# Scratch setup for the routed FFN payload buffer and the normalised-feature table in a fused GNN and expert FFN kernel

A Trainium2 kernel in raw Bass, reviewed for correctness before it was run.

## The reference

~~~python
import numpy as np
import jax
import jax.numpy as jnp
def _softmax(x, axis=-1):
    return jax.nn.softmax(x, axis=axis)
def _gelu(x):
    return jax.nn.gelu(x, approximate=True)
def _silu(x):
    return jax.nn.silu(x)
def _sigmoid(x):
    return jax.nn.sigmoid(x)
def _layernorm(x, axis=-1, eps=1e-05):
    m = jnp.mean(x, axis=axis, keepdims=True)
    v = jnp.var(x, axis=axis, keepdims=True)
    return (x - m) / jnp.sqrt(v + eps)
def _scatter_add(tgt, idx, src, axis=0):
    return tgt.at[idx].add(src)
def _segment_sum(src, seg, n):
    return jax.ops.segment_sum(src, seg, n)
kernel_name = 'mk_gnn_ffn_d1_gnn_r8_481e9d'
def setup_inputs(seed: int=0):
    np.random.seed(seed)
    _w = jnp.asarray
    def _rec_inputs():
        import jax
        import jax.numpy as jnp
        _gk = jax.random.key(seed)
        x = -0.0002117 + 1 * jax.random.normal(jax.random.fold_in(_gk, 1), (12500, 256), jnp.float32)
        src = jax.random.randint(jax.random.fold_in(_gk, 2), (200000,), 0, 12500, jnp.int32)
        dst = jnp.minimum((12500 * jax.random.uniform(jax.random.fold_in(_gk, 3), (200000,)) ** 2.0).astype(jnp.int32), 99999)
        _o = jnp.argsort(dst, stable=True)
        src = src[_o]
        dst = dst[_o]
        edge_weight = jax.random.uniform(jax.random.fold_in(_gk, 12), (200000,), jnp.float32, 0.0, 1)
        return (x, src, dst, edge_weight)
    x, src, dst, edge_weight = _rec_inputs()
    def _L0_gnn_setup():
        import jax, jax.numpy as jnp
        import numpy as np
        N_NODES = 12500
        N_EDGES = 400000
        NFEAT = 256
        NHID = 256
        def _gcn_layer(x, W, b, edge_weight, edge_src, edge_dst):
            support = x @ W
            msgs = support[edge_src] * edge_weight[:, None]
            agg = jax.ops.segment_sum(msgs, edge_dst, num_segments=N_NODES)
            return agg + b
        key = jax.random.key(seed)
        ks = jax.random.split(key, 8)
        x = jax.random.normal(ks[0], (N_NODES, NFEAT), dtype=jnp.float32)
        W1 = jax.random.normal(ks[1], (NFEAT, NHID), dtype=jnp.float32) / np.sqrt(NFEAT)
        b1 = jax.random.normal(ks[2], (NHID,), dtype=jnp.float32) * 0.01
        W2 = jax.random.normal(ks[3], (NHID, NHID), dtype=jnp.float32) / np.sqrt(NHID)
        b2 = jax.random.normal(ks[4], (NHID,), dtype=jnp.float32) * 0.01
        edge_weight = jax.random.uniform(ks[5], (N_EDGES,), dtype=jnp.float32)
        edge_src = jax.random.randint(ks[6], (N_EDGES,), 0, N_NODES, dtype=jnp.int32)
        edge_dst = jax.random.randint(ks[7], (N_EDGES,), 0, N_NODES, dtype=jnp.int32)
        return {'x': x, 'W1': W1, 'b1': b1, 'W2': W2, 'b2': b2, 'edge_weight': edge_weight, 'edge_src': edge_src, 'edge_dst': edge_dst}
    _L0_gnn_all = _L0_gnn_setup()
    _L0_gnn_in = {k: v for k, v in _L0_gnn_all.items() if k in ('W1', 'b1', 'W2', 'b2')}
    del _L0_gnn_all
    def _L0_ffn_setup():
        import jax, jax.numpy as jnp
        import numpy as np
        C = 256
        HID = 1024
        E = 8
        TEMP = 1.0
        key = jax.random.key(seed)
        ks = jax.random.split(key, 7)
        x = jax.random.normal(ks[0], (8, 2048, C), dtype=jnp.float32)
        W1 = jax.random.normal(ks[1], (C, HID), dtype=jnp.float32) * 0.02
        b1 = jnp.zeros((HID,), dtype=jnp.float32)
        Wg = jax.random.normal(ks[2], (HID, E), dtype=jnp.float32) * 0.02
        bg = jnp.zeros((E,), dtype=jnp.float32)
        Wd = jax.random.normal(ks[3], (E, HID, C), dtype=jnp.float32) * 0.02
        bd = jnp.zeros((E, C), dtype=jnp.float32)
        return {'x': x, 'W1': W1, 'b1': b1, 'Wg': Wg, 'bg': bg, 'Wd': Wd, 'bd': bd}
    _L0_ffn_all = _L0_ffn_setup()
    _L0_ffn_in = {k: v for k, v in _L0_ffn_all.items() if k in ('W1', 'b1', 'Wg', 'bg', 'Wd', 'bd')}
    del _L0_ffn_all
    return {'x': x, 'src': src, 'dst': dst, 'edge_weight': edge_weight, 'L0_gnn_W1': _L0_gnn_in['W1'], 'L0_gnn_b1': _L0_gnn_in['b1'], 'L0_gnn_W2': _L0_gnn_in['W2'], 'L0_gnn_b2': _L0_gnn_in['b2'], 'L0_ffn_W1': _L0_ffn_in['W1'], 'L0_ffn_b1': _L0_ffn_in['b1'], 'L0_ffn_Wg': _L0_ffn_in['Wg'], 'L0_ffn_bg': _L0_ffn_in['bg'], 'L0_ffn_Wd': _L0_ffn_in['Wd'], 'L0_ffn_bd': _L0_ffn_in['bd']}
def reference(x, src, dst, edge_weight, L0_gnn_W1, L0_gnn_b1, L0_gnn_W2, L0_gnn_b2, L0_ffn_W1, L0_ffn_b1, L0_ffn_Wg, L0_ffn_bg, L0_ffn_Wd, L0_ffn_bd):
    import jax
    import jax.numpy as jnp
    def _L0_gnn_ref(x, W1, b1, W2, b2, edge_weight, edge_src, edge_dst):
        import jax, jax.numpy as jnp
        import numpy as np
        N_NODES = 12500
        N_EDGES = 400000
        NFEAT = 256
        NHID = 256
        def _gcn_layer(x, W, b, edge_weight, edge_src, edge_dst):
            support = x @ W
            msgs = support[edge_src] * edge_weight[:, None]
            agg = jax.ops.segment_sum(msgs, edge_dst, num_segments=N_NODES)
            return agg + b
        h = jax.nn.elu(_gcn_layer(x, W1, b1, edge_weight, edge_src, edge_dst))
        h = jax.nn.elu(_gcn_layer(h, W2, b2, edge_weight, edge_src, edge_dst))
        return h
    def _L0_ffn_ref(x, W1, b1, Wg, bg, Wd, bd):
        import jax, jax.numpy as jnp
        import numpy as np
        C = 256
        HID = 1024
        E = 8
        TEMP = 1.0
        orig_shape = x.shape
        xf = x.reshape(-1, orig_shape[-1])
        H = jax.nn.gelu(xf @ W1 + b1, approximate=False)
        probs = jax.nn.softmax((H @ Wg + bg) / TEMP, axis=-1)
        assign = jnp.argmax(probs, axis=-1)
        out = jnp.zeros_like(xf)
        for e in range(Wd.shape[0]):
            y = H @ Wd[e] + bd[e]
            sel = (assign == e)[:, None]
            out = out + jnp.where(sel, probs[:, e:e + 1] * y, 0.0)
        return out.reshape(orig_shape)
    x = x + _L0_gnn_ref(_layernorm(x, axis=-1), L0_gnn_W1, L0_gnn_b1, L0_gnn_W2, L0_gnn_b2, edge_weight, src, dst)
    x = x + _L0_ffn_ref(_layernorm(x, axis=-1)[None], L0_ffn_W1, L0_ffn_b1, L0_ffn_Wg, L0_ffn_bg, L0_ffn_Wd, L0_ffn_bd)[0]
    return x
_drawn_inputs = setup_inputs
def setup_inputs(seed=0):
    import zlib
    import numpy as np
    out = dict(_drawn_inputs(seed))
    spreads = {'L0_ffn_b1': (0.0, 0.8), 'L0_ffn_bg': (0.0, 0.8), 'L0_ffn_bd': (0.0, 0.8)}
    factors = {'L0_gnn_b1': 5.487, 'L0_gnn_b2': 8.0, 'L0_ffn_W1': 8.0, 'L0_ffn_Wg': 8.0, 'L0_ffn_Wd': 8.0}
    for name, (base, spread) in spreads.items():
        noise = np.random.default_rng([zlib.crc32(name.encode()), seed]).standard_normal(out[name].shape)
        drawn = base * np.exp(spread * noise) if base else spread * noise
        out[name] = jnp.asarray(drawn.astype(out[name].dtype))
    for name, factor in factors.items():
        out[name] = (out[name] * factor).astype(out[name].dtype)
    return out
~~~

## The kernel before

This version read memory that it had not written, or went out of bounds:

~~~text
RuntimeError: Attempt to read data for sbuf tensor pay (id: 38) accessed memory that's partially uninitialized
~~~

Parts that the change does not touch are left out, as marked.

~~~python
import concourse.bass as bass
from concourse import mybir
from contextlib import ExitStack
P = 128
def bass_gnn_then_routed_ffn(
    nc: bass.Bass,
    x: bass.AP,
    src: bass.AP,
    dst: bass.AP,
    edge_weight: bass.AP,
    gnn_W1: bass.AP,
    gnn_b1: bass.AP,
    gnn_W2: bass.AP,
    gnn_b2: bass.AP,
    ffn_W1: bass.AP,
    ffn_b1: bass.AP,
    ffn_Wg: bass.AP,
    ffn_bg: bass.AP,
    ffn_Wd: bass.AP,
    ffn_bd: bass.AP,
    out: bass.AP,
):
    f32, i32 = mybir.dt.float32, mybir.dt.int32
    ALU, ACT, AX = mybir.AluOpType, mybir.ActivationFunctionType, mybir.AxisListType
    N, C = x.shape
    E = dst.shape[0]
    HID = ffn_W1.shape[1]
    NX = ffn_Wg.shape[1]
    KC = C // P
    KH = HID // P
    T = 4
    GE = T * P
    W = 96
    SLOTS = 4
    ITERS = -(-E // (GE * SLOTS))
    NG = ITERS * SLOTS
    NB = -(-N // P)
    NPAD = NB * P
    AGG = NPAD + W
    GCH = -(-NG // P)
    TBL = NG + 8
    FULL_ROWS = E // GE
    LAST_EDGES = E - FULL_ROWS * GE
    BODY = (GCH - 1) * P
    TAILG = NG - BODY
    PAY = HID + C + 8
    PROB = HID + C
    REG = NPAD + HID
    NT = NB + NX - 1
    NTP = 112
    FAR = float(1 << 22)
    EPS = 1e-5
    KWIN = (N - 1) // W
    assert NX * NPAD < (1 << 22) and REG >= (NT + 1) * P - 0 and TAILG <= 32
    xn_d = nc.dram_tensor("xn_scratch", [NPAD, C], f32, kind="Internal").ap()
    h1_d = nc.dram_tensor("h1_scratch", [NPAD, C], f32, kind="Internal").ap()
    pay_d = nc.dram_tensor("pay_scratch", [NPAD, PAY], f32, kind="Internal").ap()
    list_d = nc.dram_tensor("list_scratch", [NX * REG, 1], i32, kind="Internal").ap()
    gtab_d = nc.dram_tensor("group_scratch", [2, GCH * P], i32, kind="Internal").ap()
    ctx = ExitStack()
    with ctx:
        def sb(name, shape, dt=f32):
            return ctx.enter_context(nc.sbuf_tensor(name, shape, dt))
        def ps(name, shape):
            return ctx.enter_context(nc.psum_tensor(name, shape, f32))
        def sem(name):
            return ctx.enter_context(nc.semaphore(name))
        aggT = sb("aggT", [P, KC, AGG])
        rows = sb("rows", [P, SLOTS, T, C])
        tdst = sb("tdst", [P, T, TBL])
        twgt = sb("twgt", [P, T, TBL])
        tsrc = sb("tsrc", [P, T, TBL])
        idx = sb("idx", [P, SLOTS, T], i32)
        S = sb("S", [P, 2, T, W])
        Sov = sb("Sov", [P, T, W])
        cur = sb("cur", [P, T])
        woff = sb("woff", [P, KWIN + 1])
        regs = sb("regs", [1, NG, 4], i32)
        wg1 = sb("wg1", [P, KC, C])
        wg2 = sb("wg2", [P, KC, C])
        w1 = sb("w1", [P, KC, HID])
        wgate = sb("wgate", [P, KH, NX])
        b1col = sb("b1col", [P, KH])
        brow = sb("brow", [1, 2 * C + NX])
        ident = sb("ident", [P, P])
        ones = sb("ones", [P, P])
        before = sb("before", [P, P])
        iota_w = sb("iota_w", [P, W])
        stats = sb("stats", [P, T, 6])
        mv = sb("mv", [P, T, 2])
        std = sb("std", [P, T])
        rstd = sb("rstd", [P, T])
        nmr = sb("nmr", [P, T])
        stage = sb("stage", [P, 2, KC, P])
        zmin = sb("zmin", [P, 2, C])
        zexp = sb("zexp", [P, 2, C])
        hsum = sb("hsum", [P, 2, C])
        hout = sb("hout", [P, 2, C])
        HT = sb("HT", [P, 2, KH, P])
        pay = sb("pay", [P, 2, PAY])
        xb = rows[:, 0, :, :]
        xnT = rows[:, 1, :, :].rearrange("p t c -> p (t c)")[:, 0:2 * C].rearrange("p (b k n) -> p b k n", b=2, k=KC)
        xn2 = rows[:, 2, :, :]
        hid = sb("hid", [P, KH, P])
        small = sb("small", [P, 16, NX])
        node = sb("node", [P, 2])
        off = sb("off", [P, NX])
        lane = sb("lane", [P, 2])
        col = sb("col", [P, 16])
        place = sb("place", [P, 2], i32)
        nodeid = sb("nodeid", [P, 2], i32)
        prefer = sb("prefer", [P, NX])
        tnum = sb("tnum", [1, NTP])
        fill = sb("fill", [P, NX * REG // P], i32)
        flat = aggT[:, :, :].rearrange("p k n -> p (k n)")
        RW = GCH * GE
        rdst_i = flat[:, 0:RW].bitcast(i32).rearrange("p (c e) -> p c e", c=GCH)
        rsrc_i = flat[:, RW:2 * RW].bitcast(i32).rearrange("p (c e) -> p c e", c=GCH)
        rwgt = flat[:, 2 * RW:3 * RW].rearrange("p (c e) -> p c e", c=GCH)
        rdst = flat[:, 3 * RW:4 * RW].rearrange("p (c e) -> p c e", c=GCH)
        rsrc = flat[:, 4 * RW:5 * RW].rearrange("p (c e) -> p c e", c=GCH)
        rrel = flat[:, 5 * RW:6 * RW].rearrange("p (c e) -> p c e", c=GCH)
        g0 = 6 * RW
        def gvec(n, dt=f32):
            v = flat[:, g0 + n * GCH:g0 + (n + 1) * GCH]
            return v if dt is f32 else v.bitcast(dt)
        def grow(n, dt=f32):
            v = pay[0:1, :, :].rearrange("o b f -> o (b f)")[:, n * GCH * P:(n + 1) * GCH * P]
            return v if dt is f32 else v.bitcast(dt)
        wdk = flat[:, 0:NX * KH * C].rearrange("p (k xc) -> p k xc", k=KH)
        o1 = NX * KH * C
        bd = flat[0:1, o1:o1 + NX * C]
        o2 = o1 + NX * C
        pay2 = flat[:, o2:o2 + 2 * PAY].rearrange("p (b f) -> p b f", b=2)
        o3 = o2 + 2 * PAY
        obuf = flat[:, o3:o3 + 2 * C].rearrange("p (b c) -> p b c", b=2)
        ids = idx[:, 0, 0:2]
        etab = regs[0:1, :, :].rearrange("o g r -> o (g r)")[:, 0:2 * NTP].rearrange("o (r t) -> o r t", r=2)
        erow = hid[0:1, :, :].rearrange("o k n -> o (k n)")[:, 0:8 * NTP].rearrange("o (r t) -> o r t", r=8)
        assert o3 + 2 * C <= KC * AGG and g0 + 8 * GCH <= KC * AGG and 5 * GCH * P <= 2 * PAY
        pA = ps("pA", [P, 2, 512])
        pB = ps("pB", [P, 1024])
        pC = ps("pC", [P, 1024])
        pD = ps("pD", [P, 512])
        pE = ps("pE", [P, 512])
        block = ctx.enter_context(nc.Block())
        s_held = {e.engine: sem(f"held_{n}") for n, e in
                  (("sync", nc.sync), ("pool", nc.gpsimd), ("dve", nc.vector))}
        s_const = sem("constants_ready")
        s_rows_clear = sem("edge_rows_padded")
        s_rows = sem("edge_rows_loaded")
        s_w = sem("weights_loaded")
        s_tchain = sem("dve_table_step")
        s_float = sem("edge_rows_float")
        s_tT = sem("table_transposed")
        s_tcopied = sem("table_copied")
        s_gvec = sem("group_vectors_ready")
        s_gst = sem("group_vectors_stored")
        s_gld = sem("group_rows_loaded")
        s_regs = sem("register_table_ready")
        s_tbl_clear = sem("tables_cleared")
        s_xin = [sem(f"x_loaded_{i}") for i in range(SLOTS)]
        s_xst = [sem(f"xn_stored_{i}") for i in range(SLOTS)]
        s_xtail = sem("x_tail")
        s_ln = sem("dve_layernorm_step")
        s_var = sem("variance_ready")
        s_std = sem("std_ready")
        s_nmr = sem("layernorm_scales_ready")
        s_nd = sem("normalised_by_dve")
        s_na = sem("normalised_by_act")
        s_aggclear = [sem(f"aggT_cleared_{l}") for l in range(2)]
        s_idx = [sem(f"indices_staged_{l}") for l in range(2)]
        s_gath = [[sem(f"rows_gathered_{l}_{i}") for i in range(SLOTS)] for l in range(2)]
        s_S = [sem(f"S_ready_{l}") for l in range(2)]
        s_mm = [sem(f"group_multiplied_{l}") for l in range(2)]
        s_add = [sem(f"group_added_{l}") for l in range(2)]
        s_ovS = [sem(f"overflow_S_ready_{l}") for l in range(2)]
        s_ovmm = [sem(f"overflow_multiplied_{l}") for l in range(2)]
        s_ovadd = [sem(f"overflow_added_{l}") for l in range(2)]
        s_ovc = [sem(f"overflow_window_moved_{l}") for l in range(2)]
        s_stage = [sem(f"block_staged_{l}") for l in range(2)]
        s_z = [sem(f"Z_ready_{l}") for l in range(2)]
        s_zmin = [sem(f"Z_min_ready_{l}") for l in range(2)]
        s_zexp = [sem(f"Z_exp_ready_{l}") for l in range(2)]
        s_hsum = [sem(f"elu_sum_ready_{l}") for l in range(2)]
        s_hout = sem("h1_ready")
        s_h1st = [sem(f"h1_stored_{i}") for i in range(2)]
        s_fill = sem("lists_filled")
        s_xb = [sem(f"x_block_loaded_{i}") for i in range(2)]
        s_node = sem("node_numbers_ready")
        s_blk = sem("dve_block_step")
        s_var2 = sem("block_variance_ready")
        s_std2 = sem("block_std_ready")
        s_xn2 = sem("block_normalised")
        s_xT = sem("block_transposed")
        s_xTc = sem("block_transpose_copied")
        s_hT = sem("hidden_ready")
        s_hb = sem("hidden_biased")
        s_gelu = sem("hidden_activated")
        s_log = sem("logits_ready")
        s_hback = sem("hidden_transposed_back")
        s_payh = sem("payload_hidden_ready")
        s_nmx = sem("negated_max_ready")
        s_gexp = sem("gate_exp_ready")
        s_oh = sem("choice_ready")
        s_rank = sem("ranks_ready")
        s_place = sem("places_ready")
        s_pay = [sem(f"payload_stored_{i}") for i in range(2)]
        s_list = [sem(f"list_scattered_{i}") for i in range(2)]
        s_wd = sem("expert_weights_loaded")
        s_et = sem("dve_expert_table_step")
        s_etr = sem("expert_table_ready")
        s_ids = [sem(f"ids_loaded_{i}") for i in range(2)]
        s_pg = [sem(f"payload_gathered_{i}") for i in range(2)]
        s_eT = sem("expert_tile_transposed")
# ... lines 216 to 245 left out
        LNC = NB // T
        LNI = LNC // SLOTS
        LTAIL = NB - LNC * T
        LAST = N - (NB - 1) * P
        assert LNC == LNI * SLOTS and LTAIL == 2
        @block.sync
        def _(sp):
# ... lines 253 to 263 left out
            def xn_chunk(c):
                return xn_d[bass.ds(c * (T * P), T * P), :].rearrange("(t p) f -> p t f", p=P)
            for c in range(SLOTS - 1):
                sp.dma_start(rows[:, c, :, :], x_chunk(c)).then_inc(s_xin[c], 16)
# ... lines 268 to 294 left out
            sp.wait_ge(s_na, LNC + 1)
            sp.dma_start(xn_d[LNC * T * P:(NB - 1) * P, :], rows[:, SLOTS - 1, 0, :]).then_inc(s_xst[SLOTS - 1], 16)
            sp.dma_start(xn_d[(NB - 1) * P:N, :], rows[0:LAST, SLOTS - 1, 1, :]).then_inc(s_xst[SLOTS - 1], 16)
            sp.wait_ge(s_const, 10)
            sp.dma_start(list_d.rearrange("(p n) a -> p (n a)", p=P), fill[:, :]).then_inc(s_fill, 16)
# ... lines 300 to 307 left out
            def store_payload(b, b2):
                hold(sp, s_payh, 2 * b + 2)
                sp.wait_ge(s_place, b + 1)
                sp.dma_start(pay_d[bass.ds(b * P, P), :], pay[:, b2, :]).then_inc(s_pay[b2], 16)
            load_x(0, 0)
            load_x(1, 1)
# ... lines 314 to 343 left out
        def _(pool):
# ... lines 345 to 366 left out
            pool.iota(tnum[:, :], [[1, NTP]], base=0, channel_multiplier=0,
                      allow_small_or_imprecise_dtypes=True).then_inc(s_const, 1)
            for layer, table in ((0, xn_d), (1, h1_d)):
                if layer == 0:
                    pool.wait_ge(s_tcopied, 3 * GCH)
# ... lines 372 to 419 left out
        def _(act):
# ... lines 421 to 438 left out
            for i in runs(act, LNI):
                for s in range(SLOTS):
                    ln(SLOTS * i + s, s, T)
            ln(LNC, SLOTS - 1, LTAIL)
            for layer in range(2):
                def stage_idx(g, s):
                    act.activation(idx[:, s, :], tsrc[:, :, bass.ds(g, 1)].rearrange("p t g -> p (t g)"),
                                   ACT.Copy).then_inc(s_idx[layer], 1)
                for s in range(SLOTS):
                    if layer:
                        act.wait_ge(s_gath[0][s], 16 * T * ITERS)
                    stage_idx(s, s)
                with act.Fori(0, ITERS - 1) as i:
                    for s in range(SLOTS):
                        act.wait_ge(s_gath[layer][s], 16 * T * (i + 1))
                        stage_idx(SLOTS * i + SLOTS + s, s)
                act.wait_ge(s_add[layer], NG)
                def elu(b, b2):
                    act.wait_ge(s_zmin[layer], b + 1)
                    act.activation(zexp[:, b2, :], zmin[:, b2, :], ACT.Exp).then_inc(s_zexp[layer], 1)
                def put_stage(b, b2):
                    need(act, s_z[layer], b - 1)
                    act.activation(stage[:, b2, :, :], aggT[:, :, bass.ds(b * P, P)], ACT.Copy)\
                       .then_inc(s_stage[layer], 1)
                def h1(i, b, b2):
                    act.wait_ge(s_hsum[layer], b + 1)
                    need(act, s_h1st[b2], 16 * i)
                    act.activation(hout[:, b2, :], hsum[:, b2, :], ACT.Copy, bias=-1.0).then_inc(s_hout, 1)
                if layer == 0:
                    put_stage(0, 0)
                    for i in runs(act, NB // 2):
                        for b2 in range(2):
                            b = 2 * i + b2
                            if not isinstance(i, int) or b + 1 < NB:
                                put_stage(b + 1, 1 - b2)
                            elu(b, b2)
                            h1(i, b, b2)
                else:
                    for i in runs(act, NB // 2):
                        for b2 in range(2):
                            b = 2 * i + b2
                            put_stage(b, b2)
                            elu(b, b2)
                            act.wait_ge(s_var2, b + 1)
                            act.activation(col[:, 8:9], col[:, 1:2], ACT.Sqrt, bias=eps_col).then_inc(s_std2, 1)
                            act.wait_ge(s_hb, b + 1)
                            act.activation(HT[:, b2, :, :], hid[:, :, :], ACT.Gelu).then_inc(s_gelu, 1)
                            act.wait_ge(s_nmx, b + 1)
                            act.activation(small[:, 0, :], pE[:, 0:NX], ACT.Exp, bias=col[:, 3:4],
                                           accum_out=col[:, 4:5]).then_inc(s_gexp, 1)
                            act.wait_ge(s_hback, b + 1)
                            need(act, s_pay[b2], 16 * i)
                            act.activation(pay[:, b2, 0:HID // 2], pC[:, 0:HID // 2], ACT.Copy).then_inc(s_payh, 1)
            with act.Fori(0, NTP // 2) as i:
                for b2 in range(2):
                    t = 2 * i + b2
                    act.wait_ge(s_eT, t + 1)
                    act.activation(HT[:, b2, 0:KH // 2, :], pB[:, 0:512].rearrange("p (k n) -> p k n", k=KH // 2),
                                   ACT.Copy).then_inc(s_eTa, 1)
        @block.vector
        def _(dve):
            v = nc.vector
            lnc = Steps(dve, s_ln)
            lnc.then(v.memset(col[:, 15:16], EPS))
            tc = Steps(dve, s_tchain)
            dve.wait_ge(s_rows, 9 * 16)
            parts = ((P, slice(0, GCH - 1)), (TAILG, slice(GCH - 1, GCH)))
            for n, c in parts:
                v.tensor_copy(rsrc[0:n, c, :], rsrc_i[0:n, c, :]).then_inc(s_float, 1)
                tc.then(v.tensor_copy(rdst[0:n, c, :], rdst_i[0:n, c, :]))
            LO, HI, D, Q = gvec(0), gvec(1), gvec(2), gvec(3)
            LOi, Di, Qi, NVi = gvec(4, i32), gvec(5, i32), gvec(6, i32), gvec(7, i32)
            tc.then(v.memset(flat[:, g0:g0 + 2 * GCH], 0.0))
            for n, c in parts:
                v.tensor_reduce(LO[0:n, c], rdst[0:n, c, :], axis=AX.X, op=ALU.min)
                tc.then(v.tensor_reduce(HI[0:n, c], rdst[0:n, c, :], axis=AX.X, op=ALU.max))
            for c in range(GCH):
                n = P if c < GCH - 1 else TAILG
                v.tensor_scalar(rrel[0:n, c, :], rdst[0:n, c, :], LO[0:n, c:c + 1], None, ALU.subtract)\
                 .then_inc(s_float, 1)
            assert W == 96
            tc.then(v.tensor_tensor(D, HI, LO, ALU.subtract))
            tc.then(v.tensor_copy(Di, D))
            tc.then(v.tensor_scalar(Qi, Di, 5, None, ALU.arith_shift_right))
            tc.then(v.tensor_copy(Q, Qi))
            tc.then(v.tensor_scalar(D, Q, 21846.0, None, ALU.mult))
            tc.then(v.tensor_copy(Di, D))
            tc.then(v.tensor_scalar(NVi, Di, 16, None, ALU.arith_shift_right))
            v.tensor_copy(LOi, LO).then_inc(s_gvec, 1)
            def ln(c, s, n, first=False):
                for t in range(n):
                    last = v.bn_stats(stats[:, t, :], rows[:, s, t, :])
                lnc.then(last, own=True)
                for t in range(n):
                    last = v.bn_aggr(mv[:, t, :], stats[:, t, :])
                last.then_inc(s_var, 1)
                dve.wait_ge(s_std, c + 1)
                need(dve, s_na, c)
                lnc.then(v.reciprocal(rstd[:, 0:n], std[:, 0:n]))
                v.scalar_tensor_tensor(out=nmr[:, 0:n], in0=mv[:, 0:n, 0], scalar=-1.0, in1=rstd[:, 0:n],
                                       op0=ALU.mult, op1=ALU.mult).then_inc(s_nmr, 1)
                for t in range(n // 2):
                    last = v.tensor_scalar(rows[:, s, t, :], rows[:, s, t, :], mv[:, t, 0:1], rstd[:, t:t + 1],
                                           ALU.subtract, ALU.mult)
                last.then_inc(s_nd, 1)
            def ln_base(i):
                lnc.base, lnc.n = 1 + 2 * SLOTS * i, 0
            for i in runs(dve, LNI):
                ln_base(i)
                for s in range(SLOTS):
                    dve.wait_ge(s_xin[s], 16 * (i + 1))
                    ln(SLOTS * i + s, s, T)
            lnc.base, lnc.n = 1 + 2 * LNC, 0
            dve.wait_ge(s_xtail, 32)
            ln(LNC, SLOTS - 1, LTAIL)
            dve.wait_ge(s_gld, 32)
            NVr, LOr, NVf, INC, STA = grow(0, i32), grow(1, i32), grow(2), grow(3), grow(4)
            tc.then(v.tensor_copy(NVf, NVr))
            tc.then(v.tensor_tensor_scan(INC, NVf, NVf, 0.0, ALU.add, ALU.bypass))
            tc.then(v.tensor_tensor(STA, INC, NVf, ALU.subtract))
            for r, frm in ((0, STA), (1, INC), (2, LOr), (3, LOr)):
                last = v.tensor_copy(regs[0:1, :, r], frm[:, 0:NG])
            last.then_inc(s_regs, 1)
            def build_S(layer, g, half):
                need(dve, s_mm[layer], g - 1)
                for t in range(T):
                    last = v.tensor_scalar(S[:, half, t, :], iota_w[:, :], tdst[:, t, bass.ds(g, 1)],
                                           twgt[:, t, bass.ds(g, 1)], ALU.is_equal, ALU.mult)
                last.then_inc(s_S[layer], 1)
            def add_group(layer, g, half):
                ws = dve.value_load(regs[0:1, bass.ds(g, 1), 0], min_val=0, max_val=NG * P)
                we = dve.value_load(regs[0:1, bass.ds(g, 1), 1], min_val=0, max_val=NG * P)
                base = dve.value_load(regs[0:1, bass.ds(g, 1), 2], min_val=0, max_val=N - 1)
                hold(dve, s_add[layer], g)
                with dve.If(ws < we):
                    with dve.Fori(ws, we) as w:
                        k = within(w - ws + 1, 1, KWIN)
                        v.tensor_scalar(cur[:, :], tdst[:, :, bass.ds(g, 1)].rearrange("p t g -> p (t g)"),
                                        woff[:, bass.ds(k, 1)], None, ALU.subtract).then_inc(s_ovc[layer], 1)
                        dve.wait_ge(s_ovc[layer], w + 1)
                        for t in range(T):
                            last = v.tensor_scalar(Sov[:, t, :], iota_w[:, :], cur[:, t:t + 1],
                                                   twgt[:, t, bass.ds(g, 1)], ALU.is_equal, ALU.mult)
                        last.then_inc(s_ovS[layer], 1)
                        dve.wait_ge(s_ovmm[layer], w + 1)
                        at = within(base + k * W, 0, N - 1)
                        far = aggT[:, :, bass.ds(at, W)]
                        v.tensor_tensor(far, far, pB[:, 0:KC * W].rearrange("p (k n) -> p k n", k=KC), ALU.add)\
                         .then_inc(s_ovadd[layer], 1)
                        hold(dve, s_ovadd[layer], w + 1)
                dve.wait_ge(s_mm[layer], g + 1)
                to = aggT[:, :, bass.ds(base, W)]
                v.tensor_tensor(to, to, pA[:, half, 0:KC * W].rearrange("p (k n) -> p k n", k=KC), ALU.add)\
                 .then_inc(s_add[layer], 1)
            bc0 = Steps(dve, s_node)
            dve.wait_ge(s_const, 10)
            dve.wait_ge(s_tcopied, 3 * GCH)
            dve.wait_ge(s_tbl_clear, 3)
            dve.wait_ge(s_regs, 1)
            bc0.then(v.tensor_copy(node[:, :], lane[:, :]))
            for layer in range(2):
                dve.wait_ge(s_aggclear[layer], 1)
                build_S(layer, 0, 0)
                for i in runs(dve, ITERS):
                    for s in range(SLOTS):
                        g = SLOTS * i + s
                        if not isinstance(i, int) or g + 1 < NG:
                            build_S(layer, g + 1, (s + 1) % 2)
                        add_group(layer, g, s % 2)
                def elu_sum(b, b2):
                    dve.wait_ge(s_z[layer], b + 1)
                    need(dve, s_zexp[layer], b - 1)
                    v.tensor_scalar(zmin[:, b2, :], pA[:, b2, 0:C], 0.0, None, ALU.min).then_inc(s_zmin[layer], 1)
                    dve.wait_ge(s_zexp[layer], b + 1)
                    return v.scalar_tensor_tensor(out=hsum[:, b2, :], in0=pA[:, b2, 0:C], scalar=0.0,
                                                  in1=zexp[:, b2, :], op0=ALU.max, op1=ALU.add)
                if layer == 0:
                    for i in runs(dve, NB // 2):
                        for b2 in range(2):
                            b = 2 * i + b2
                            need(dve, s_hout, b - 1)
                            elu_sum(b, b2).then_inc(s_hsum[layer], 1)
            def x1_part(i, b, b2):
                elu_sum(b, b2).then_inc(s_hsum[1], 1)
                dve.wait_ge(s_hsum[1], b + 1)
                dve.wait_ge(s_xb[b2], 16 * (i + 1))
                need(dve, s_pay[b2], 16 * i)
                x1 = pay[:, b2, HID:HID + C]
                bc.then(v.scalar_tensor_tensor(out=x1, in0=hsum[:, b2, :], scalar=-1.0, in1=xb[:, b2, :],
                                               op0=ALU.add, op1=ALU.add))
                bc.then(v.bn_stats(stats[:, 0, :], x1), own=True)
                v.bn_aggr(col[:, 0:2], stats[:, 0, :]).then_inc(s_var2, 1)
                dve.wait_ge(s_std2, b + 1)
                bc.then(v.reciprocal(col[:, 2:3], col[:, 8:9]))
                need(dve, s_xT, b - 1)
                v.tensor_scalar(xn2[:, b2, :], x1, col[:, 0:1], col[:, 2:3], ALU.subtract, ALU.mult)\
                 .then_inc(s_xn2, 1)
                dve.wait_ge(s_xT, b + 1)
                v.tensor_copy(xnT[:, b2, :, :], pD[:, 0:C].rearrange("p (k n) -> p k n", k=KC)).then_inc(s_xTc, 1)
            def hidden_part(b):
                dve.wait_ge(s_hT, b + 1)
                need(dve, s_gelu, b)
                v.tensor_tensor(hid[:, :, :], pB[:, :].rearrange("p (k n) -> p k n", k=KH),
                                b1col[:, :].unsqueeze(2).to_broadcast([P, KH, P]), ALU.add).then_inc(s_hb, 1)
            def gate_part(i, b, b2):
                dve.wait_ge(s_log, b + 1)
                bc.then(v.tensor_reduce(col[:, 5:6], pE[:, 0:NX], axis=AX.X, op=ALU.max))
                v.tensor_scalar(col[:, 3:4], col[:, 5:6], -1.0, None, ALU.mult).then_inc(s_nmx, 1)
                dve.wait_ge(s_hback, b + 1)
                v.tensor_copy(pay[:, b2, HID // 2:HID], pC[:, HID // 2:HID]).then_inc(s_payh, 1)
                dve.wait_ge(s_gexp, b + 1)
                e, sc, oh, a, oa = (small[:, n, :] for n in range(5))
                v.tensor_reduce(col[:, 6:7], e, axis=AX.X, op=ALU.max)
                bc.then(v.reciprocal(col[:, 7:8], col[:, 4:5]))
                v.tensor_scalar(pay[:, b2, PROB:PROB + 1], col[:, 6:7], col[:, 7:8], None, ALU.mult)
                bc.then(v.scalar_tensor_tensor(out=sc, in0=e, scalar=col[:, 6:7], in1=prefer[:, :],
                                               op0=ALU.is_equal, op1=ALU.mult))
                bc.then(v.tensor_reduce(col[:, 9:10], sc, axis=AX.X, op=ALU.max))
                bc.then(v.tensor_scalar(col[:, 10:11], node[:, 0:1], float(N), None, ALU.is_lt))
                v.tensor_scalar(oh, sc, col[:, 9:10], col[:, 10:11], ALU.is_equal, ALU.mult).then_inc(s_oh, 1)
                bc.then(v.tensor_scalar(col[:, 11:12], col[:, 10:11], -FAR, FAR, ALU.mult, ALU.add))
                dve.wait_ge(s_rank, b + 1)
                need(dve, s_place, b)
                bc.then(v.tensor_tensor(a, pE[:, NX:2 * NX], off[:, :], ALU.add))
                bc.then(v.tensor_tensor(oa, a, oh, ALU.mult))
                bc.then(v.tensor_reduce(col[:, 12:13], oa, axis=AX.X, op=ALU.add))
                need(dve, s_list[b2], 16 * i)
                v.tensor_scalar(place[:, b2:b2 + 1], col[:, 12:13], col[:, 11:12], None, ALU.add)
                v.tensor_copy(nodeid[:, b2:b2 + 1], node[:, 0:1])
                v.tensor_scalar(node[:, 0:1], node[:, 0:1], float(P), None, ALU.add)
                v.tensor_tensor(off[:, :], off[:, :], pE[:, 2 * NX:3 * NX], ALU.add).then_inc(s_place, 1)
            bc = Steps(dve, s_blk)
            PER = 12
            for i in runs(dve, NB // 2):
                for b2 in range(2):
                    b = 2 * i + b2
                    bc.base, bc.n = PER * b, 0
                    x1_part(i, b, b2)
                    hidden_part(b)
                    gate_part(i, b, b2)
                    assert bc.n == PER, bc.n
            et = Steps(dve, s_et)
            dve.wait_ge(s_place, NB)
            n_e, tiles, ends, starts = (small[0:1, n, :] for n in range(5, 9))
            ti = small[0:1, 9, :].bitcast(i32)
            tj = small[0:1, 10, :].bitcast(i32)
            first = small[0:1, 11, :]
            et.then(v.tensor_scalar(first, prefer[0:1, :], -float(REG), float(REG * NX), ALU.mult, ALU.add))
            et.then(v.tensor_tensor(n_e, off[0:1, :], first, ALU.subtract))
            et.then(v.tensor_scalar(n_e, n_e, float(P - 1), None, ALU.add))
            et.then(v.tensor_copy(ti, n_e))
            et.then(v.tensor_scalar(tj, ti, 7, None, ALU.arith_shift_right))
            et.then(v.tensor_copy(tiles, tj))
            et.then(v.tensor_tensor_scan(ends, tiles, tiles, 0.0, ALU.add, ALU.bypass))
            et.then(v.tensor_tensor(starts, ends, tiles, ALU.subtract))
            ex, at, tmp = erow[0:1, 0, :], erow[0:1, 1, :], erow[0:1, 2, :]
            et.then(v.memset(erow[0:1, 0:2, :], 0.0))
            for e in range(1, NX):
                et.then(v.tensor_scalar(tmp, tnum[:, :], starts[0:1, e:e + 1], None, ALU.is_ge))
                et.then(v.tensor_tensor(ex, ex, tmp, ALU.add))
                et.then(v.scalar_tensor_tensor(out=at, in0=tmp, scalar=starts[0:1, e:e + 1], in1=at,
                                               op0=ALU.mult, op1=ALU.max))
            et.then(v.tensor_tensor(tmp, tnum[:, :], at, ALU.subtract))
            et.then(v.tensor_scalar(tmp, tmp, float(P), None, ALU.mult))
            et.then(v.scalar_tensor_tensor(out=at, in0=ex, scalar=float(REG), in1=tmp, op0=ALU.mult, op1=ALU.add))
            v.tensor_scalar(etab[0:1, 0, :], ex, float(C), None, ALU.mult)
            v.tensor_copy(etab[0:1, 1, :], at).then_inc(s_etr, 1)
            with dve.Fori(0, NTP // 2) as i:
                for b2 in range(2):
                    t = 2 * i + b2
                    dve.wait_ge(s_eT, t + 1)
                    v.tensor_copy(HT[:, b2, KH // 2:KH, :],
                                  pB[:, 512:1024].rearrange("p (k n) -> p k n", k=KH // 2)).then_inc(s_eTd, 1)
                    dve.wait_ge(s_y, t + 1)
                    v.scalar_tensor_tensor(out=obuf[:, b2, :], in0=pA[:, b2, 0:C], scalar=pay2[:, b2, PROB:PROB + 1],
                                           in1=pay2[:, b2, HID:HID + C], op0=ALU.mult, op1=ALU.add).then_inc(s_o, 1)
        @block.tensor
        def _(pe):
            mm = nc.tensor.matmul
            pe.wait_ge(s_const, 2)
            n = 0
            for table, want in ((rrel, None), (rsrc, None), (rwgt, None)):
                for c in range(GCH):
                    cnt = P if c < GCH - 1 else TAILG
                    if n == 0:
                        pe.wait_ge(s_float, 2 + GCH)
                        pe.wait_ge(s_rows, 9 * 16)
                    need(pe, s_tcopied, n - 1)
                    for t in range(T):
                        at = (n % 2) * 512 + t * P
                        last = nc.tensor.transpose(pB[:, at:at + cnt], table[0:cnt, c, t * P:(t + 1) * P],
                                                   ident[0:cnt, 0:cnt])
                    last.then_inc(s_tT, 1)
                    n += 1
            pe.wait_ge(s_tcopied, 3 * GCH)
            pe.wait_ge(s_regs, 1)
            def products(layer, slot, Sx, to, semaphore):
                for k in range(KC):
                    for t in range(T):
                        last = mm(to[:, k * W:(k + 1) * W], rows[:, slot, t, k * P:(k + 1) * P], Sx[:, t, :],
                                  start=(t == 0), stop=(t == T - 1))
                last.then_inc(semaphore, 1)
            for layer in range(2):
                for i in runs(pe, ITERS):
                    for s in range(SLOTS):
                        g = SLOTS * i + s
                        ws = pe.value_load(regs[0:1, bass.ds(g, 1), 0], min_val=0, max_val=NG * P)
                        we = pe.value_load(regs[0:1, bass.ds(g, 1), 1], min_val=0, max_val=NG * P)
                        pe.wait_ge(s_gath[layer][s], 16 * T * (i + 1))
                        with pe.If(ws < we):
                            with pe.Fori(ws, we) as w:
                                pe.wait_ge(s_ovS[layer], w + 1)
                                products(layer, s, Sov, pB, s_ovmm[layer])
                        pe.wait_ge(s_S[layer], g + 1)
                        need(pe, s_add[layer], g - 1)
                        products(layer, s, S[:, s % 2, :, :], pA[:, s % 2, :], s_mm[layer])
                pe.wait_ge(s_add[layer], NG)
                wg, bat = (wg1, 0) if layer == 0 else (wg2, C)
                if layer == 0:
                    pe.wait_ge(s_w, 8 * 16)
                def z_part(b, b2):
# ... lines 760 to 815 left out
_INS = ['x', 'src', 'dst', 'edge_weight', 'L0_gnn_W1', 'L0_gnn_b1', 'L0_gnn_W2', 'L0_gnn_b2',
        'L0_ffn_W1', 'L0_ffn_b1', 'L0_ffn_Wg', 'L0_ffn_bg', 'L0_ffn_Wd', 'L0_ffn_bd']
def kernel(**inputs):
# ... lines 819 to 824 left out
    for name in _INS:
        a = _np.ascontiguousarray(inputs[name])
        arrays[f"in_{name}_dram"] = a
        args.append(nc.dram_tensor(f"in_{name}_dram", a.shape, _mybir.dt.from_np(a.dtype), kind="ExternalInput").ap())
    args.append(nc.dram_tensor("out_0_dram", inputs['x'].shape, _mybir.dt.float32, kind="ExternalOutput").ap())
# ... lines 830 to 834 left out
~~~

## The change

The payload row of each node carries the hidden vector, the residual input, the gate probability and a few columns of padding, and it is stored to DRAM whole. The change clears the probability and padding columns of both payload buffers once on VectorE, before the graph layers begin, so that every stored column has a value. It also sizes the DRAM table of normalised features to the real node count, so the table that the first layer gathers from holds only rows the layernorm pass stores.

~~~diff
--- before.py
+++ after.py
@@ -51,9 +51,9 @@
     FAR = float(1 << 22)
     EPS = 1e-5
     KWIN = (N - 1) // W
     assert NX * NPAD < (1 << 22) and REG >= (NT + 1) * P - 0 and TAILG <= 32
-    xn_d = nc.dram_tensor("xn_scratch", [NPAD, C], f32, kind="Internal").ap()
+    xn_d = nc.dram_tensor("xn_scratch", [N, C], f32, kind="Internal").ap()
     h1_d = nc.dram_tensor("h1_scratch", [NPAD, C], f32, kind="Internal").ap()
     pay_d = nc.dram_tensor("pay_scratch", [NPAD, PAY], f32, kind="Internal").ap()
     list_d = nc.dram_tensor("list_scratch", [NX * REG, 1], i32, kind="Internal").ap()
     gtab_d = nc.dram_tensor("group_scratch", [2, GCH * P], i32, kind="Internal").ap()
@@ -595,8 +595,9 @@
             dve.wait_ge(s_tcopied, 3 * GCH)
             dve.wait_ge(s_tbl_clear, 3)
             dve.wait_ge(s_regs, 1)
             bc0.then(v.tensor_copy(node[:, :], lane[:, :]))
+            bc0.then(v.memset(pay[:, :, PROB:PAY], 0.0))
             for layer in range(2):
                 dve.wait_ge(s_aggclear[layer], 1)
                 build_S(layer, 0, 0)
                 for i in runs(dve, ITERS):
~~~

## The check

The check is the build for the chip, then a run in the instruction-level simulator with its race detector on. The run must end, and the outputs must be finite and agree with the reference within bounds. The ways it can end:

A. it passes
B. a data race: two accesses to the same memory (SBUF, PSUM or DRAM) that nothing orders, a PSUM bank conflict among them
C. a semaphore race: a wait that different increments can meet, or an increment or clear that is not ordered with a wait and can change what the wait sees
D. deadlock or hang: instructions wait on each other for ever, whether the build finds the cycle, the simulator stops, or the run times out
E. NaN or inf turns up in an output or on the way
F. wrong values: finite, but they differ from the reference by more than the check allows
G. a read of memory that was never written or still holds another tile's data, or an access out of bounds
H. the build refuses the kernel: no space, an operand or instruction that the hardware rules do not allow, or a check of the builder such as low-precision accumulation
I. the chip stops the program with an error

## The review, before the run

The sizes that matter are N=12500, C=256, HID=1024 and NX=8. They give NB=98, NPAD=12544, NG=392, GCH=4, PAY=1288, PROB=1280 and REG=13568.

**Coverage of `pay`.**
- ScalarE writes columns 0:512 and VectorE writes 512:1024.
- The `x1` op writes 1024:1280, and the gate writes only `PROB:PROB+1`.
- Columns 1281:1288 had no writer, yet `sp.dma_start(pay_d[...], pay[:, b2, :])` reads all 1288. This matches the reported error.
- `v.memset(pay[:, :, PROB:PAY], 0.0)` covers 1280:1288 for both buffers on all 128 partitions. No later op un-writes them, so one clear serves all 98 blocks.

**Alias with the register-table rows.** This is the main hazard of the new line.
- `grow(n)` occupies flat columns 512n to 512n+511 of partition 0 of `pay`. The memset hits flat 1280:1288 and 2568:2576.
- The first range lies inside `grow(2)`, which is `NVf`. The second lies past `grow(4)`, which ends at 2560.
- The last reader of `NVf` is `tc.then(v.tensor_tensor(STA, INC, NVf, ALU.subtract))`. It is waited for, and `regs` is then copied out.
- The memset follows `dve.wait_ge(s_regs, 1)`, so nothing live is lost.
- The DMA rows are `grow(0)` and `grow(1)`, columns 0:1024. They are disjoint from the memset and were already awaited by `s_gld`.

**Ordering to the store.**
- `bc0.then` should increment and await `s_node`, now to 2; its body is not shown. The added increment comes from the same engine in order, so a wait for 1 elsewhere would still be met by the first.
- The probability write precedes `s_place`, which SP awaits.
- Reuse is guarded by `need(dve, s_pay[b2], 16 * i)` and the same wait on ScalarE.

**`xn_d` at N rows.**
- The 24 full chunks end at 12288. The tails are 12288:12416 and 12416:12500, so every shown store fits.
- Source ids are below 12500. The value used for padded edges is not shown, but the gather ran to completion before.
- `h1_d` keeps NPAD rows, as its whole-block use needs.

**Block loop.**
- `bc` counts 12 steps, equal to `PER`.
- `pE` alternates: VectorE max, then `s_nmx`, ScalarE exp, `s_gexp`, `s_oh`, the rank matmuls, and `s_rank`. The shown accesses do not collide on that bank.
- `pC` is split by bank between ScalarE and VectorE.
- `s_payh` cannot reach 2b+2 early. ScalarE's copy in block b+1 needs a Gelu whose input VectorE makes only after its block-b copy.

**Expert phase.** The earlier run stopped before this, so it deserves the least trust.
- Tiles total at most 105 against `NTP`=112. Padding tiles stay inside region 7 if `starts[7]` is at least 6, which ordinary routing gives.
- `wdk`, `bd`, `pay2` and `obuf` end at column 21520 of 25280 in the dead `aggT`.
- VectorE writes `obuf[:, b2]` with no visible wait on the scatter two tiles back. The id buffer has the same two-deep reuse, so its reload should await that scatter and order `obuf` through gather, PE and `s_y`. That code is not shown.
- PE order protects `HT`. The two `pB` halves are separate banks.
- `list_d` and `out` take indirect scatters with two semaphores, so two may be in flight. Their valid rows are distinct.
- Pad nodes get `FAR`, beyond the list, and should be dropped.

**Numerics.**
- Aggregating before the weight matmul is algebraically equal to the reference.
- `NV` is exactly D // 96 here.
- ELU, first-index argmax through `prefer`, and `obuf` = prob·y + x1 agree with the reference.
- A near tie in the gate could misroute a token, but that is rare in fp32.

The changed lines close the reported fault. The remaining risk is in the unshown expert DMA waits.

A 0.60, B 0.12, C 0.03, D 0.03, E 0.02, F 0.10, G 0.07, H 0.02, I 0.01

Forecast: A

## The result

The version passed the check.

## Why

**The payload clear decides it.** `store_payload` runs `sp.dma_start(pay_d[bass.ds(b * P, P), :], pay[:, b2, :])`, which reads all 1288 columns of a row.

The block loop writes 0:512 from ScalarE, 512:1024 and 1024:1280 from VectorE, and column 1280 through `pay[:, b2, PROB:PROB + 1]`. No shown line of the earlier version wrote 1281:1288 for the store. The earlier run's message, `sbuf tensor pay (id: 38) accessed memory that's partially uninitialized`, fits that gap.

The new line `bc0.then(v.memset(pay[:, :, PROB:PAY], 0.0))` writes 1280:1288 in both buffers on every partition, and the check now passes. The clear comes after the register-table work, so it cannot have repaired an earlier read of `pay`. The failing read was therefore a later one, and the store is the only shown later read that reaches those columns.

One clear is enough for 98 blocks, because of the cleared columns the loop overwrites just 1280 and leaves the padding alone. Clearing buffer 0 only would leave the store of block 1 reading unwritten columns (not run).

**The aliased register rows.** `grow(2)` is flat 1024:1536 of partition 0 of `pay`, and the clear touches flat 1280:1288 inside it. Its last reader is `tc.then(v.tensor_tensor(STA, INC, NVf, ALU.subtract))`, which precedes the `regs` copies and `s_regs`.

The clear follows `dve.wait_ge(s_regs, 1)`. Its other range, flat 2568:2576, lies past `grow(4)`, which ends at 2560. Placed between the copy into `NVf` and the scan, the clear would zero the extra-window counts of groups 256 to 263 (not run).

**Order from clear to store.** The clear and the probability write are both on VectorE, and the store waits with `sp.wait_ge(s_place, b + 1)`, raised by the last VectorE step of the block. A buffer is rewritten only after `need(dve, s_pay[b2], 16 * i)` and the same line on ScalarE.

`s_payh` is raised by two engines, so the count 2b+2 must not be met by two increments from one of them.
- ScalarE's copy for the next block sits behind `act.wait_ge(s_hb, b + 1)`, and VectorE raises that only after its own copy for this block.
- VectorE's copy for the next block sits behind `dve.wait_ge(s_zexp[layer], b + 1)`, and ScalarE raises that only after its own copy for this block.

**The table at N rows.** The layernorm stores end at 24·512 = 12288, then 12416, then 12500, the last as `rows[0:LAST, SLOTS - 1, 1, :]` with `LAST` = 84. Storing all 128 rows of that block would now run 44 rows past the table (not run).

The first payload store needs `s_place`, which VectorE raises only after both layers have aggregated. The earlier run, with the larger table, had therefore already finished the layer-0 gathers. The resize was not needed for the reported error. No run with only one of the two edits is shown.

**What stays open.** The pass covers the expert phase, but the lines that order the reuse of `obuf` and the id buffer are left out, so their margin is not shown.

The overflow branch `ws < we` may hardly run on these inputs. With dst = 12500·u², 512 sorted edges span about 64·u nodes, under `W` = 96, so ordinary groups need no extra window. The pass says little about that branch.

## On a chip

The Trainium skill's page "ScalarE: Activation LUTs" gives generation budgets of 400 ULP for exp and 65536 for sqrt, and this kernel feeds sqrt into the layernorm and picks an expert by an argmax that a near tie could flip. Nothing shown gives a result or a time on a chip.

## The review in hindsight

The forecast was right. The deciding step was to list the writers of each column of `pay` against the full-row store, conclude that "Columns 1281:1288 had no writer", and then compute where the clear falls against the aliased `grow` rows: flat 1280:1288 and 2568:2576, after the last reader of `NVf`. That closed both the old fault and the most likely new one.

The `s_payh` argument was half done. It ruled out two ScalarE increments standing in for VectorE's, but not two VectorE increments standing in for ScalarE's. The line `dve.wait_ge(s_zexp[layer], b + 1)` closes that direction and was there to quote.

The review also accepted the exactness of `NV` as D // 96 without asking whether the inputs make it nonzero. The reference's distribution suggests that it is zero for ordinary groups, so a pass would barely test the overflow loop.

Its doubt about the expert-phase reuse rested on lines that are left out, and the passing run shows no fault there.

## What to carry to other kernels

When a DMA stores a whole padded row, list the writers of every column in every buffer; padding that nobody reads back is still read by the store. When adding a clear to a buffer that also serves as scratch under another view, convert both to the same flat offsets and check that the clear is ordered after the scratch's last writer and last reader. When two engines raise one semaphore, check that neither can supply the other's share of the count.
